# Final residual add moved from an SBUF load-and-add to an accumulating DMA onto the output, with the planner and semaphores adapted

A Trainium2 kernel in raw Bass, reviewed for correctness before it was run.

## The reference

~~~python
import numpy as np
import jax
import jax.numpy as jnp
def _softmax(x, axis=-1):
    return jax.nn.softmax(x, axis=axis)
def _gelu(x):
    return jax.nn.gelu(x, approximate=True)
def _silu(x):
    return jax.nn.silu(x)
def _sigmoid(x):
    return jax.nn.sigmoid(x)
def _layernorm(x, axis=-1, eps=1e-05):
    m = jnp.mean(x, axis=axis, keepdims=True)
    v = jnp.var(x, axis=axis, keepdims=True)
    return (x - m) / jnp.sqrt(v + eps)
def _scatter_add(tgt, idx, src, axis=0):
    return tgt.at[idx].add(src)
def _segment_sum(src, seg, n):
    return jax.ops.segment_sum(src, seg, n)
kernel_name = 'mk_macaron_d1_jaxref_r4_0ed17a'
def setup_inputs(seed: int=0):
    np.random.seed(seed)
    _w = jnp.asarray
    def _L0_attn_setup():
        import jax, jax.numpy as jnp
        from jax import lax
        import numpy as np
        EPS = 1e-05
        def _rms(v, w):
            return v * lax.rsqrt(jnp.mean(v * v, axis=-1, keepdims=True) + EPS) * w
        def _selective_scan(u, delta, A, Bm, Cm, D, gate):
            Bsz, I, L = u.shape
            N = A.shape[1]
            def step(s, inp):
                u_t, d_t, B_t, C_t = inp
                dA = jnp.exp(d_t[..., None] * A)
                dBu = d_t[..., None] * B_t[:, None, :] * u_t[..., None]
                s = dA * s + dBu
                y = jnp.einsum('bin,bn->bi', s, C_t)
                return (s, y)
            xs = (u.transpose(2, 0, 1), delta.transpose(2, 0, 1), Bm.transpose(1, 0, 2), Cm.transpose(1, 0, 2))
            s0 = jnp.zeros((Bsz, I, N), u.dtype)
            _, ys = lax.scan(step, s0, xs)
            y = ys.transpose(1, 2, 0) + D[:, None] * u
            return y * jax.nn.silu(gate)
        key = jax.random.key(seed)
        ks = jax.random.split(key, 13)
        H, I, N, K, R = (512, 1024, 16, 4, 128)
        B, L = (2, 512)
        sc = lambda d: 1.0 / np.sqrt(d)
        return {'x': jax.random.normal(ks[0], (B, L, H), jnp.float32), 'W_in': jax.random.normal(ks[1], (2 * I, H), jnp.float32) * sc(H), 'conv_w': jax.random.normal(ks[2], (I, K), jnp.float32) * sc(K), 'conv_b': jax.random.normal(ks[3], (I,), jnp.float32) * 0.01, 'Wx': jax.random.normal(ks[4], (R + 2 * N, I), jnp.float32) * sc(I), 'dt_ln_w': jnp.ones((R,), jnp.float32), 'b_ln_w': jnp.ones((N,), jnp.float32), 'c_ln_w': jnp.ones((N,), jnp.float32), 'Wdt': jax.random.normal(ks[5], (I, R), jnp.float32) * sc(R), 'dt_bias': jax.random.normal(ks[6], (I,), jnp.float32) * 0.1 - 4.0, 'A': -jax.random.uniform(ks[7], (I, N), jnp.float32, 0.5, 16.0), 'D': jnp.ones((I,), jnp.float32), 'Wout': jax.random.normal(ks[8], (H, I), jnp.float32) * sc(I)}
    _L0_attn_in = _L0_attn_setup()
    def _L0_ffn_setup():
        import jax, jax.numpy as jnp
        import numpy as np
        HIDDEN = 512
        INTER = 1408
        B, S = (2, 512)
        def _ternary(key, shape):
            return jax.random.randint(key, shape, -1, 2).astype(jnp.float32)
        key = jax.random.key(seed)
        ks = jax.random.split(key, 7)
        x = jax.random.normal(ks[0], (B, S, HIDDEN), dtype=jnp.float32)
        gate_w = _ternary(ks[1], (INTER, HIDDEN))
        up_w = _ternary(ks[2], (INTER, HIDDEN))
        down_w = _ternary(ks[3], (HIDDEN, INTER))
        gate_s = jax.random.uniform(ks[4], (INTER,), minval=0.01, maxval=0.1, dtype=jnp.float32)
        up_s = jax.random.uniform(ks[5], (INTER,), minval=0.01, maxval=0.1, dtype=jnp.float32)
        down_s = jax.random.uniform(ks[6], (HIDDEN,), minval=0.01, maxval=0.1, dtype=jnp.float32)
        return {'x': x, 'gate_w': gate_w, 'up_w': up_w, 'down_w': down_w, 'gate_s': gate_s, 'up_s': up_s, 'down_s': down_s}
    _L0_ffn_in = _L0_ffn_setup()
    _d = {'L0_attn_x': _L0_attn_in['x'], 'L0_attn_W_in': _L0_attn_in['W_in'], 'L0_attn_conv_w': _L0_attn_in['conv_w'], 'L0_attn_conv_b': _L0_attn_in['conv_b'], 'L0_attn_Wx': _L0_attn_in['Wx'], 'L0_attn_dt_ln_w': _L0_attn_in['dt_ln_w'], 'L0_attn_b_ln_w': _L0_attn_in['b_ln_w'], 'L0_attn_c_ln_w': _L0_attn_in['c_ln_w'], 'L0_attn_Wdt': _L0_attn_in['Wdt'], 'L0_attn_dt_bias': _L0_attn_in['dt_bias'], 'L0_attn_A': _L0_attn_in['A'], 'L0_attn_D': _L0_attn_in['D'], 'L0_attn_Wout': _L0_attn_in['Wout'], 'L0_ffn_gate_w': _L0_ffn_in['gate_w'], 'L0_ffn_up_w': _L0_ffn_in['up_w'], 'L0_ffn_down_w': _L0_ffn_in['down_w'], 'L0_ffn_gate_s': _L0_ffn_in['gate_s'], 'L0_ffn_up_s': _L0_ffn_in['up_s'], 'L0_ffn_down_s': _L0_ffn_in['down_s']}
    _x0 = _d['L0_attn_x']
    _d['L0_attn_x'] = jax.random.normal(jax.random.fold_in(jax.random.key(seed), 1), (4, 1024, 512), dtype=_x0.dtype)
    del _x0
    return _d
def reference(L0_attn_x, L0_attn_W_in, L0_attn_conv_w, L0_attn_conv_b, L0_attn_Wx, L0_attn_dt_ln_w, L0_attn_b_ln_w, L0_attn_c_ln_w, L0_attn_Wdt, L0_attn_dt_bias, L0_attn_A, L0_attn_D, L0_attn_Wout, L0_ffn_gate_w, L0_ffn_up_w, L0_ffn_down_w, L0_ffn_gate_s, L0_ffn_up_s, L0_ffn_down_s):
    def _L0_attn_ref(x, W_in, conv_w, conv_b, Wx, dt_ln_w, b_ln_w, c_ln_w, Wdt, dt_bias, A, D, Wout):
        import jax, jax.numpy as jnp
        from jax import lax
        import numpy as np
        EPS = 1e-05
        def _rms(v, w):
            return v * lax.rsqrt(jnp.mean(v * v, axis=-1, keepdims=True) + EPS) * w
        def _selective_scan(u, delta, A, Bm, Cm, D, gate):
            Bsz, I, L = u.shape
            N = A.shape[1]
            def step(s, inp):
                u_t, d_t, B_t, C_t = inp
                dA = jnp.exp(d_t[..., None] * A)
                dBu = d_t[..., None] * B_t[:, None, :] * u_t[..., None]
                s = dA * s + dBu
                y = jnp.einsum('bin,bn->bi', s, C_t)
                return (s, y)
            xs = (u.transpose(2, 0, 1), delta.transpose(2, 0, 1), Bm.transpose(1, 0, 2), Cm.transpose(1, 0, 2))
            s0 = jnp.zeros((Bsz, I, N), u.dtype)
            _, ys = lax.scan(step, s0, xs)
            y = ys.transpose(1, 2, 0) + D[:, None] * u
            return y * jax.nn.silu(gate)
        proj = jnp.einsum('blh,oh->bol', x, W_in)
        h, gate = jnp.split(proj, 2, axis=1)
        I = h.shape[1]
        K = conv_w.shape[1]
        conv = lax.conv_general_dilated(h, conv_w[:, None, :], window_strides=(1,), padding=[(K - 1, 0)], dimension_numbers=('NCH', 'OIH', 'NCH'), feature_group_count=I)
        h = jax.nn.silu(conv + conv_b[None, :, None])
        ssm_p = jnp.einsum('bil,oi->blo', h, Wx)
        R = Wdt.shape[1]
        N = A.shape[1]
        ts, Bm, Cm = jnp.split(ssm_p, [R, R + N], axis=-1)
        ts = _rms(ts, dt_ln_w)
        Bm = _rms(Bm, b_ln_w)
        Cm = _rms(Cm, c_ln_w)
        dt = jnp.einsum('blr,ir->bil', ts, Wdt)
        delta = jax.nn.softplus(dt + dt_bias[None, :, None])
        y = _selective_scan(h, delta, A, Bm, Cm, D, gate)
        return jnp.einsum('bil,hi->blh', y, Wout)
    def _L0_ffn_ref(x, gate_w, up_w, down_w, gate_s, up_s, down_s):
        import jax, jax.numpy as jnp
        import numpy as np
        HIDDEN = 512
        INTER = 1408
        B, S = (2, 512)
        def _ternary(key, shape):
            return jax.random.randint(key, shape, -1, 2).astype(jnp.float32)
        b, s, h = x.shape
        xf = x.reshape(b * s, h)
        g = jnp.einsum('th,ih->ti', xf, gate_w) * gate_s
        u = jnp.einsum('th,ih->ti', xf, up_w) * up_s
        hdn = jax.nn.silu(g) * u
        out = jnp.einsum('ti,hi->th', hdn, down_w) * down_s
        return out.reshape(b, s, -1)
    x = L0_attn_x
    x = x + 0.5 * _L0_ffn_ref(_layernorm(x, axis=-1), L0_ffn_gate_w, L0_ffn_up_w, L0_ffn_down_w, L0_ffn_gate_s, L0_ffn_up_s, L0_ffn_down_s)
    x = x + _L0_attn_ref(_layernorm(x, axis=-1), L0_attn_W_in, L0_attn_conv_w, L0_attn_conv_b, L0_attn_Wx, L0_attn_dt_ln_w, L0_attn_b_ln_w, L0_attn_c_ln_w, L0_attn_Wdt, L0_attn_dt_bias, L0_attn_A, L0_attn_D, L0_attn_Wout)
    x = x + 0.5 * _L0_ffn_ref(_layernorm(x, axis=-1), L0_ffn_gate_w, L0_ffn_up_w, L0_ffn_down_w, L0_ffn_gate_s, L0_ffn_up_s, L0_ffn_down_s)
    return x
_drawn_inputs = setup_inputs
def setup_inputs(seed=0):
    import zlib
    import numpy as np
    out = dict(_drawn_inputs(seed))
    spreads = {'L0_attn_dt_ln_w': (1.0, 0.6),
     'L0_attn_b_ln_w': (1.0, 0.6),
     'L0_attn_c_ln_w': (1.0, 0.6),
     'L0_attn_D': (1.0, 0.2)}
    factors = {'L0_attn_conv_b': 8.0, 'L0_attn_dt_bias': 49.936, 'L0_attn_Wx': 8.0, 'L0_attn_Wdt': 8.0}
    for name, (base, spread) in spreads.items():
        noise = np.random.default_rng([zlib.crc32(name.encode()), seed]).standard_normal(out[name].shape)
        drawn = base * np.exp(spread * noise) if base else spread * noise
        out[name] = jnp.asarray(drawn.astype(out[name].dtype))
    for name, factor in factors.items():
        out[name] = (out[name] * factor).astype(out[name].dtype)
    return out
~~~

## The kernel before

This version passed the check below.

Parts that the change does not touch are left out, as marked.

~~~python
from contextlib import ExitStack
import numpy as np
import concourse.bass as bass
from concourse import mybir
P = 128
TC = 512
NCH = 8
H = 512
NI = 8
N = 16
J = 11
R = 128
XW = R + 2 * N
HALO = 3
SLOTS = 3
NT = 2
NM = 6 - NT
CUT = 2
LAG = 3
SHARED = (4, 8, 12)
DIRECT = (0, 1, 2)
EARLY = ("ffn", "prep_in")
DEPTH0 = 3
OPENING = (("ffn1", 0), ("prep_in", 0), ("dt0", 0), ("dt1", 0), ("gates", 0), ("dt2", 0), ("dt3", 0),
           ("ffn1", 1), ("prep_in", 1), ("ffn1", 2), ("dt0", 1), ("dt1", 1), ("dt2", 1), ("dt3", 1),
           ("prep_in", 2), ("ffn1", 3), ("dt0", 2), ("dt1", 2))
CLOSING = (("dt1", 7), ("post", 5), ("dt2", 7), ("post", 6), ("dt3", 7), ("ffn2", 5), ("ffn2", 6),
           ("post", 7), ("ffn2", 7))
ROUND = (("ffn1", 0), ("dt1", 1), ("dt2", 1), ("post", LAG), ("dt3", 1), ("prep_in", 0), ("ffn2", LAG),
         ("dt0", 0))
KIND = dict(ffn1=0, prep_in=1, ffn2=2)
GU, DN, WIN, WO = 0, 2 * J, 3 * J, 3 * J + 16
NPIECE = 3 * J + 16 + 8
EPS = 1e-5
F32 = mybir.dt.float32
F32R = mybir.dt.float32r
ALU = mybir.AluOpType
ACT = mybir.ActivationFunctionType
C_GS, C_US, C_DS, C_CW, C_CB, C_DTB, C_D, C_A = 0, 11, 22, 26, 58, 66, 74, 82
C_TLN = 210
NCONST = 211
H_GS, H_US, H_DS, H_CW, H_CB = 0, 11, 22, 26, 58
PARTS = ((0, 0), (0, 1), (1, 0))
HALF = ((0, 0), (0, 1))
FIRST = {
    "pe": dict(l=0, t=0, m=1),
    "act": dict(l=0, z=1, m=1, c=1, t=3, s=4, d=5),
    "dve": dict(l=0, z=1, m=1, c=1, d=2, t=3, s=4),
    "pool": dict(l=0, m=1, c=1, d=2, t=3, s=4),
    "sp": {},
}
SPARE = {("pe", "t"): 0.4, ("act", "t"): 0.0, ("pool", "t"): 0.0, ("act", "s"): 0.0, ("pool", "s"): 0.0}
MARGIN = 0.3
DWELL = 12.0
ISSUE, LAND = 0.42, 2.5
LATE = {"pe": 0.3, "act": 0.13, "dve": 0.13, "pool": 0.15}
PEF = 1.12
class Unit:
    def __init__(self, kind, c=None):
        self.kind = kind
        self.c = c
class Lane:
    def __init__(self, e):
        self.e = e
        self.past = {}
    def wait_ge(self, *events):
        for sem, value in events:
            if self.past.get(sem, 0) < value:
                self.past[sem] = value
                self.e.wait_ge(sem, value)
def width(ap):
    n = 1
    for d in ap.shape[1:]:
        n *= d
    return n
class Sketch:
    def __init__(self, eng):
        self.eng = eng
        self.begin()
    def begin(self):
        self.events, self.time, self.up, self.table = [], 0.0, None, None
    def wait_ge(self, *events):
        self.events += events
    def then_inc(self, sem, by):
        self.up = sem, by
    def took(self, n, more=0.0):
        if self.eng == "act":
            self.time += 0.17 + n / 1200.0 + more
        elif self.eng == "dve":
            self.time += 0.09 + n / 960.0 + more
        else:
            self.time += 0.08 + n / 455.0 + more
        return self
    def matmul(self, out, a, b, is_transpose=False, **k):
        self.time += PEF * (0.107 if is_transpose else max(width(out) / 2400.0, 0.107))
        return self
    def activation(self, out, a, f, bias=None, scale=None, **k):
        if f == ACT.Ln:
            self.table = "ln"
        elif f in (ACT.Tanh, ACT.Exp):
            self.table = "tanh"
        return self.took(width(out), 0.1 if f == ACT.Identity and scale is not None else 0.0)
    def tensor_scalar(self, out, *a, **k):
        return self.took(width(out))
# ... lines 105 to 111 left out
        return self.took(16)
    def tensor_reduce(self, out, a, *k):
        return self.took(width(a))
    def tensor_tensor(self, out, a, b, op):
        return self.took(80 * width(out) if op == ALU.pow else width(out))
    def scalar_tensor_tensor(self, out, *a, **k):
        return self.took(width(out), 0.06)
    def tensor_tensor_scan(self, out, a, b, init, *k):
        return self.took(2 * width(out), 0.0 if init == 0.0 else 0.06)
    def dma_start(self, out, a):
        size = 4
        for d in out.shape:
            size *= d
        self.time += size / 370e3
        return self
class Plan:
    def __init__(self):
        self.reach, self.now, self.clock, self.owner = {}, {}, {}, {}
        self.table, self.switched, self.dma = None, 0.0, 0.0
    def order(self, threads):
        heads, out = {}, {eng: [] for eng in threads}
        for eng, those in threads.items():
            rank = FIRST[eng]
            heads[eng] = []
# ... lines 136 to 139 left out
        while any(heads.values()):
            best = None
            for eng, those in heads.items():
                free = self.clock.get(eng, 0.0)
                for h in those:
                    name, rank, s, _ = h
                    spare = 0.0 if eng == "sp" or name == "z" else SPARE.get((eng, name), MARGIN)
                    at = free
                    for sem, value in s.events:
                        r = self.reach.get((sem, value)) if self.now.get(sem, 0) >= value else None
                        if r is None:
                            break
                        at = max(at, r + (0.0 if self.owner[sem] == eng else spare))
                    else:
                        cost = at
                        if eng == "act" and s.table and self.table and s.table != self.table:
                            cost = max(cost, self.switched + (DWELL if s.table == "ln" and name != "l" else 0.0))
                        cost += 0.01 * rank
                        if best is None or cost < best[0]:
                            best = cost, at, eng, h
            assert best is not None, "the threads wait for each other"
            _, at, eng, h = best
            name, _, s, _ = h
            out[eng].append(name)
            if eng == "sp":
                self.clock[eng] = at + ISSUE
                self.dma = max(self.dma, at + ISSUE) + s.time
                end = max(self.dma, at) + LAND
            else:
                if eng == "act" and s.table:
                    if self.table and s.table != self.table:
                        at += 1.3
                        self.switched = at
                    self.table = s.table
                end = at + s.time
                self.clock[eng] = end
                end += LATE[eng]
            if s.up is not None:
                sem, by = s.up
                n = self.now.get(sem, 0)
                self.now[sem] = n + by
                self.owner[sem] = None if eng == "sp" else eng
                self.reach[sem, n + by] = max(end, self.reach.get((sem, n), 0.0))
            if not self.ahead(h):
                heads[eng].remove(h)
        return out
    def ahead(self, h):
        h[2].begin()
        return next(h[3], "end") != "end"
class Soft:
    pass
class Book:
    def __init__(self, sems, light):
# ... lines 193 to 201 left out
        self.free, self.sfree = {}, {}
        self.norm_out, self.rows_in, self.rows_out = {}, {}, {}
        self.direct = {}
        self.early = {}
        self.following = None
        self.slot_free = [()] * SLOTS
        self.slot_at = 0
        self.ring_tok = {}
        self.first_half = True
        self.small = None
        self.check = None
        self.stores = []
        self.scans, self.turns = 0, 0
        self.first_stage()
# ... lines 216 to 229 left out
    def raw_load(self, n):
# ... lines 231 to 235 left out
        return k, u.there
    def staged(self, kind, n, slot, k, there, before, late=False):
        u = self.add("z", Unit(kind))
        u.n, u.slot, u.k, u.there, u.before, u.late = n, slot, k, there, before, late
# ... lines 240 to 310 left out
    def stats(self, tt, there):
# ... lines 312 to 315 left out
        return u.mv
    def norm(self, s, c, mv):
        u = self.add("l", Unit("norm", c))
        u.s, u.mv = s, mv
# ... lines 320 to 378 left out
    def ffn(self, one, c, within=None):
        S = self.S
# ... lines 381 to 391 left out
        for j in range(J):
# ... lines 393 to 398 left out
            u.th_before = self.get(("th", u.q))
            if not self.light:
                self.slot_free[u.slot] += (u.gate,)
            if opened is not None:
                done.append(self.lift(opened, "hd", j - 1))
            u.aa = self.up(S.v_aa)
# ... lines 405 to 417 left out
        self.free["xT"] = (u.up,)
        if not first:
            self.next_xT("ffn")
        if one:
            self.tail(J, DN, "down", done, "x", "x2", 1, c)
        else:
            self.tail(J, DN, "down", done, "x3", "out", None, c)
    def lift(self, of, name, k):
        u = self.add("m", Unit("lift"))
        u.h, u.k, u.hd, u.before = of.h, k, of.hd, self.get("act")
        u.hi = self.up(self.S.a_hi)
        u.lo = self.up(self.S.g_lo)
        self.free["hd", of.h] = (u.hi, u.lo)
        return u.hi, u.lo
    def tail(self, nk, piece, kind, ready, src, dst, s, c, middle=None):
        S = self.S
        there = None
        if not self.first_half:
            there = self.rows_load(src, c, self.get("tb4") + self.rows_out.get((src, c), ()))
        one = self.light and nk == J
        at_end = dst == "out" and c == NCH - 1
        banks = [self.bank() for tt in range(4)]
        for k in range(nk):
            if middle and k == 4:
                middle()
            u = self.add("m", Unit("down", c))
            u.half = k % 2 if one else 0
# ... lines 445 to 449 left out
            u.bank = [b for b, _ in banks]
            u.bank_before = [free for _, free in banks]
            u.pe = [self.up(S.p_down) for tt in range(4)] if u.end else [self.up(S.p_down)]
            if u.half == 1 or not one or u.end:
                self.slot_free[slot] += (u.pe[-1],)
        self.free["act"] = (u.pe[-1],)
        v = self.add("m", Unit("settle", c))
        v.scaled, v.at_end, v.bank, v.pe, v.there = kind == "down", at_end, u.bank, u.pe, there
        v.before, v.out, v.sum, v.kept = self.get("tb0"), [], [], []
        v.dst = dst
        for tt in range(4):
            v.out.append(self.up(S.v_out))
            if v.scaled:
                v.sum.append(self.up(S.v_sum if at_end and tt % 2 else S.g_sum))
            else:
                v.sum.append(v.out[-1])
            self.bank_free[v.bank[tt]] = (v.out[tt],)
            if at_end:
                v.kept.append(self.up(S.st_x, 16))
            if dst != "out":
                mv = self.stats(tt, v.sum[tt])
        if not at_end:
            v.kept.append(self.up(S.st_x, 16))
        self.add("x_out", v)
        if at_end:
            self.stores.append(v.kept[-1])
            return
        if v.scaled:
            self.free["tb0"] = (v.sum[3],)
        self.rows_out[dst, c] = (v.kept[0],)
        self.free["tb4"] = (v.kept[0],)
        if dst == "out":
            self.stores.append(v.kept[0])
        else:
            xn = self.norm(s, c, mv)
            if (s == 1 and c in DIRECT) or (s == 2 and c == NCH - 1):
                self.direct[s, c] = xn
    def prep_in(self, c):
        S = self.S
        xT = self.turn(self.direct[1, c], "tb") if c in DIRECT else self.ready_xT((1, c))
        if c + 1 < NCH:
            self.pre_norm(c + 1)
        if c in DIRECT:
            self.prefetch(0)
        even = c % 2 == 0
        if not even:
            u = self.add("c", Unit("halo", c))
            u.saved, u.before = self.saved, self.get("hfix")
            u.terms = self.up(S.g_halo, 3)
            u.sum = [self.up(S.g_halo) for k in range(3)]
            self.halo = u.sum[-1]
            self.free["hsave"] = (u.sum[-1],)
        else:
            self.saved = [None] * NI
# ... lines 504 to 507 left out
        for i in range(NI):
# ... lines 509 to 518 left out
            if even:
                u.edge_before = self.get("hsave")
                u.edge = self.saved[i] = self.up(S.v_save)
            else:
                self.free["hfix"] = (u.tap0,)
# ... lines 524 to 545 left out
    def conv_end(self, u, keys):
        S = self.S
# ... lines 548 to 560 left out
    def gate(self, c, i, xT):
        S = self.S
# ... lines 563 to 588 left out
    def close_x(self):
# ... lines 590 to 592 left out
        S = self.S
# ... lines 594 to 617 left out
    def dt0(self, c):
        S = self.S
# ... lines 620 to 654 left out
    def soft_start(self, c, part):
        S = self.S
# ... lines 657 to 716 left out
    def post(self, c):
        S = self.S
# ... lines 719 to 769 left out
    def scan(self, c):
        S = self.S
# ... lines 772 to 858 left out
    def first_stage(self):
        S = self.S
# ... lines 861 to 895 left out
    def main(self):
# ... lines 897 to 936 left out
        for kind, c in order:
# ... lines 938 to 950 left out
            self.following = None
            if later and later[0][0] in KIND and later[0] not in in_place:
                self.following = KIND[later[0][0]], later[0][1]
            within = {j: (lambda k=k, m=m: self.stage(k, m)) for j, (k, m) in inner.get((kind, c), {}).items()}
            self.stage(kind, c, within)
    def stage(self, kind, c, within=None):
        if kind == "ffn1":
            self.ffn(True, c, within)
        elif kind == "ffn2":
            self.ffn(False, c)
        elif kind == "prep_in":
            self.prep_in(c)
# ... lines 963 to 966 left out
        elif kind == "post":
            self.post(c)
        elif c or kind != "dt1":
            self.softplus(c, int(kind[2]))
def macaron(nc, x_in, wp_in, wx_in, wdt_in, const_in, lnw_in, ds_in, ident_in, out):
    ctx = ExitStack()
    with ctx:
        def sb(name, shape, dt=F32):
            return ctx.enter_context(nc.sbuf_tensor(name, shape, dt))
        def dram(name, shape, dt=F32):
            return nc.dram_tensor(name, shape, dt).ap()
        def sem(name):
            return ctx.enter_context(nc.semaphore(name))
        def sems(name, n):
            return [sem(f"{name}{i}") for i in range(n)]
        wsp = dram("wsp", [NPIECE, P, 2, 512])
        xn_d = [dram(f"xn{s}_d", [NCH * TC, H]) for s in range(3)]
        x2_d = dram("x2_d", [NCH * TC, H])
        x3_d = dram("x3_d", [NCH * TC, H])
        u_d = dram("u_d", [NCH, NI, P, TC])
        sg_d = dram("sg_d", [NCH, NI, P, TC])
        dl_d = dram("dl_d", [NCH, NI, P, TC])
        du_d = dram("du_d", [NCH, NI, P, TC])
        b_d = dram("b_d", [NCH, N, TC])
        y_d = dram("y_d", [NCH * TC, NI * P])
        wring = sb("wring", [P, SLOTS, 2, 512], F32R)
        wxs = sb("wxs", [P, 2, NI, XW], F32R)
        wdts = sb("wdts", [P, 2, NI * P], F32R)
# ... lines 995 to 1000 left out
        hd = sb("hd", [P, 3, TC])
        tb = sb("tb", [P, 8, TC])
        tsT = sb("tsT", [P, 2, TC], F32R)
        ssb = sb("ssb", [P, 4, XW])
# ... lines 1005 to 1008 left out
        st = sb("st", [P, 4, 6])
        mv = sb("mv", [P, 4, 2])
        ve = sb("ve", [P, 4])
        rs = sb("rs", [P, 4])
# ... lines 1013 to 1035 left out
        pm = [ctx.enter_context(nc.psum_tensor(f"pm{i}", [P, 512], F32)) for i in range(NM)]
        pa = [ctx.enter_context(nc.psum_tensor(f"pa{i}", [P, 512], F32)) for i in range(2)]
        pt = [ctx.enter_context(nc.psum_tensor(f"pt{i}", [P, 512], F32)) for i in range(NT)]
        parts = sbuf[:, 1:3, :, :].rearrange("p a (b c) n -> p (a b) c n", c=2)
        S = Unit("semaphores")
        S.p_turn, S.p_gate, S.p_up, S.p_down = sem("p_turn"), sem("p_gate"), sem("p_up"), sem("p_down")
        S.p_in, S.p_gt, S.p_x, S.p_ts, S.p_bt = sem("p_in"), sem("p_gt"), sem("p_x"), sem("p_ts"), sem("p_bt")
        S.p_dt, S.p_yt, S.p_sc, S.p_flag = sem("p_dt"), sem("p_yt"), sem("p_sc"), sem("p_flag")
        S.a_piece, S.a_small, S.a_xhi, S.a_th, S.a_hi = sem("a_piece"), sem("a_small"), sem("a_xhi"), sem("a_th"), sem("a_hi")
        S.a_xn, S.a_tap, S.a_cth, S.a_chi, S.a_gth = sem("a_xn"), sem("a_tap"), sem("a_cth"), sem("a_chi"), sem("a_gth")
        S.a_ss, S.a_sq, S.a_ts, S.a_tshi, S.a_bt = sem("a_ss"), sem("a_sq"), sem("a_ts"), sem("a_tshi"), sem("a_bt")
        S.a_dtx, S.a_exp, S.a_carry, S.a_cmul = sem("a_dtx"), sem("a_exp"), sem("a_carry"), sem("a_cmul")
        S.v_const, S.v_piece, S.v_small, S.v_flag = sem("v_const"), sem("v_piece"), sem("v_small"), sem("v_flag")
        S.v_st, S.v_mv, S.v_xlo, S.v_aa, S.v_hd = sem("v_st"), sem("v_mv"), sem("v_xlo"), sem("v_aa"), sem("v_hd")
        S.v_out, S.v_sum, S.v_save, S.v_tap, S.v_u = sem("v_out"), sem("v_sum"), sem("v_save"), sem("v_tap"), sem("v_u")
        S.v_g, S.v_tslo, S.v_yu, S.v_yg = sem("v_g"), sem("v_tslo"), sem("v_yu"), sem("v_yg")
        S.v_scan, S.v_cmac = sem("v_scan"), sem("v_cmac")
        S.g_const, S.g_one, S.g_ve, S.g_rs, S.g_nb = sem("g_const"), sem("g_one"), sem("g_ve"), sem("g_rs"), sem("g_nb")
        S.g_lo, S.g_sum, S.g_halo, S.g_clo = sem("g_lo"), sem("g_sum"), sem("g_halo"), sem("g_clo")
        S.g_xs, S.g_rr, S.g_bc, S.g_bn, S.g_ct = sem("g_xs"), sem("g_rr"), sem("g_bc"), sem("g_bn"), sem("g_ct")
        S.g_dbu, S.g_cadd = sem("g_dbu"), sem("g_cadd")
        for name in ("l", "d"):
            s = Soft()
            s.abs, s.exp, s.one, s.one2 = sem(f"s{name}_abs"), sem(f"s{name}_exp"), sem(f"s{name}_one"), sem(f"s{name}_one2")
            s.q, s.relu, s.ln, s.l = sem(f"s{name}_q"), sem(f"s{name}_relu"), sem(f"s{name}_ln"), sem(f"s{name}_l")
            s.d, s.du = sem(f"s{name}_d"), sem(f"s{name}_du")
            if name == "l":
                S.soft_l = s
            else:
                S.soft_d = s
        S.l_const, S.l_x, S.l_xn, S.l_ud, S.l_wd = sem("l_const"), sem("l_x"), sem("l_xn"), sem("l_ud"), sem("l_wd")
        S.l_w, S.l_wx, S.l_raw, S.l_late = sems("l_w", SLOTS), sems("l_wx", 2), sems("l_raw", 4), sems("l_late", 4)
        S.l_u, S.l_g, S.l_y = sems("l_u", 5), sems("l_g", 5), sems("l_y", 2)
        S.l_dl, S.l_du, S.l_b = sems("l_dl", 4), sems("l_du", 4), sems("l_b", 2)
        S.st_x, S.st_xn, S.st_g, S.st_b = sem("st_x"), sem("st_xn"), sem("st_g"), sem("st_b")
        S.st_dl, S.st_du = sem("st_dl"), sem("st_du")
        S.st_u, S.st_y, S.st_p, S.st_q = sems("st_u", 3), sems("st_y", 2), sems("st_p", 4), sems("st_q", 4)
        def col(i, n=1):
            return cst[:, i:i + n]
        def hc(i):
            return csh[:, i:i + 1]
        def rows(d, c):
            return d[c * TC:(c + 1) * TC, :].rearrange("(t p) h -> p t h", p=P)
        dram_rows = dict(x=x_in, x2=x2_d, x3=x3_d, out=out)
        conv_row = aa[:, 0, :], aa[:, 1, :], th[:, 0, :]
        soft_row = dict(spX=spx[:, :, :], spE=spe[:, :, :], spW=spw[:, :, :],
                        spX1=acc[:, 0:2, :], spE1=acc[:, 2:4, :], spW1=sbuf[:, 2, 0:2, :])
        post_u = [th[:, q, :] for q in range(2)] + [act[:, 0, k, :].bitcast(F32) for k in range(NI, J)]
        post_g = [aa[:, q, :] for q in range(2)] + [act[:, 1, k, :].bitcast(F32) for k in range(NI, J)]
        y_rows = xT[:, :, :, :].bitcast(F32)
        small_m = NI * XW // 2
        small_stage = [b[:, :, :].rearrange("p a n -> p (a n)")[:, 0:small_m] for b in (dls, dus)]
        wx_flat = wxs[:, :, :, :].rearrange("p a k n -> p a (k n)")
# ... lines 1089 to 1093 left out
        def staged_in(u):
            return tb[:, u.k, :] if u.late else sbuf[:, 0, u.k, :]
        def staged_out(u):
            return parts[:, u.slot, :, :].bitcast(F32R) if u.kind == "part" else wring[:, u.slot, :, :]
# ... lines 1098 to 1101 left out
        def post_bank(u):
            return dict(pm=pm, pt=pt, pa=pa)[u.ps][u.bank]
        def pe_main(units):
            def program(q, e):
                for u in units:
                    if u.kind == "turn":
                        src = tb if u.src == "tb" else xnb
                        for k in range(4):
                            q.wait_ge(u.there, *u.bank_before[k])
                            for t in range(4):
                                ins = e.matmul(pm[u.bank[k]][:, t * P:(t + 1) * P], src[:, t, k * P:(k + 1) * P],
                                               ident[:, :], is_transpose=True, start=True, stop=True)
                                if t == 3:
                                    ins.then_inc(S.p_turn, 1)
# ... lines 1116 to 1171 left out
                    elif u.kind == "dt0":
# ... lines 1173 to 1180 left out
                        e.matmul(pm[u.bank2][:, 0:P], bn[:, :, :].rearrange("p a b -> p (a b)"), ident[:, :],
                                 is_transpose=True, start=True, stop=True).then_inc(S.p_bt, 1)
                        yield
                    elif u.kind == "dt":
# ... lines 1185 to 1214 left out
        def pe_flag(units):
            def program(q, e):
                for u in units:
                    if u.kind == "flag":
                        q.wait_ge(u.any, u.one)
                        e.matmul(pt[0][0:1, 0:1], lored[:, 1:2], lored[:, 2:3], start=True,
                                 stop=True).then_inc(S.p_flag, 1)
                        yield
            return program
# ... lines 1224 to 1373 left out
        def act_pieces(units):
            def program(q, e):
                for u in units:
# ... lines 1377 to 1390 left out
                    elif u.kind == "split_dt":
                        q.wait_ge(u.scaled)
                        e.activation(wdts[:, 0, :], wd_stage, ACT.Copy).then_inc(S.a_small, 1)
                        yield
            return program
        def dve_main(units):
            def program(q, e):
                for u in units:
# ... lines 1399 to 1411 left out
                                               ALU.mult, ALU.mult).then_inc(S.v_hd, 1)
                        yield
                    elif u.kind == "settle":
                        for tt in range(4):
                            if u.scaled:
                                q.wait_ge(u.pe[tt], *u.before)
                                e.tensor_tensor(tb[:, tt, :], pm[u.bank[tt]][:, :], dsb[:, :],
                                                ALU.mult).then_inc(S.v_out, 1)
                                yield
                                if u.at_end and tt % 2:
                                    q.wait_ge(u.out[tt], u.there)
                                    e.tensor_tensor(tb[:, 4 + tt, :], tb[:, tt, :], tb[:, 4 + tt, :],
                                                    ALU.add).then_inc(S.v_sum, 1)
                                    yield
                            else:
                                q.wait_ge(u.pe[tt], u.there)
                                e.scalar_tensor_tensor(tb[:, 4 + tt, :], pm[u.bank[tt]][:, :], 0.5, tb[:, 4 + tt, :],
                                                       ALU.mult, ALU.add).then_inc(S.v_out, 1)
                                yield
                    elif u.kind == "gate":
                        q.wait_ge(u.th, *u.hd_before)
                        e.scalar_tensor_tensor(hd[:, 2, :], th[:, 1, :], 1.0, pm[u.bank][:, :], ALU.add,
                                               ALU.mult).then_inc(S.v_g, 1)
# ... lines 1435 to 1449 left out
        def dve_conv(units):
            def program(q, e):
                for u in units:
                    if u.kind == "in":
                        a, x, i = conv_row[u.key], pm[u.bank], u.i
                        q.wait_ge(u.tap0)
                        if not u.halo:
                            q.wait_ge(*u.edge_before)
                            e.tensor_copy(hsave[:, i, 0:HALO], x[:, TC - HALO:TC]).then_inc(S.v_save, 1)
                            yield
                        for k in range(1, 4):
                            if k > 1:
                                q.wait_ge(u.tap[k - 2])
                            e.scalar_tensor_tensor(a[:, k:TC], x[:, 0:TC - k], hc(H_CW + 4 * i + 3 - k), a[:, k:TC],
                                                   ALU.mult, ALU.add).then_inc(S.v_tap, 1)
                            yield
                    elif u.kind == "conv_end":
                        q.wait_ge(u.th, *u.h_before)
                        e.scalar_tensor_tensor(hd[:, u.h, :], pm[u.bank][:, :], 1.0, conv_row[u.key], ALU.add,
                                               ALU.mult).then_inc(S.v_u, 1)
                        yield
            return program
# ... lines 1472 to 1488 left out
        def dve_small(units):
            def program(q, e):
                for u in units:
                    if u.kind == "stats":
                        q.wait_ge(u.there)
                        e.bn_stats(st[:, u.tt, :], tb[:, 4 + u.tt, :]).then_inc(S.v_st, 1)
                        yield
                        q.wait_ge(u.st, *u.before)
                        e.bn_aggr(mv[:, u.tt, :], st[:, u.tt, :]).then_inc(S.v_mv, 1)
                        yield
                    elif u.kind[:4] == "soft":
# ... lines 1500 to 1527 left out
        def dve_pieces(units):
            def program(q, e):
                for u in units:
# ... lines 1531 to 1553 left out
                    elif u.kind == "flag":
                        q.wait_ge(u.check)
                        e.tensor_reduce(lored[:, 0:1], losum[:, :], mybir.AxisListType.X, ALU.add).then_inc(S.v_flag, 1)
                        yield
                        q.wait_ge(u.sum)
                        e.tensor_scalar(lored[:, 1:2], lored[:, 0:1], 0.0, None, ALU.is_gt).then_inc(S.v_flag, 1)
                        yield
# ... lines 1561 to 1576 left out
            return program
        def pool_main(units):
            def program(q, e):
                for u in units:
                    if u.kind == "lift":
                        q.wait_ge(u.hi)
                        e.tensor_tensor(act[:, 1, u.k, :], hd[:, u.h, :], act[:, 0, u.k, :],
                                        ALU.subtract).then_inc(S.g_lo, 1)
                        yield
                    elif u.kind == "settle" and u.scaled:
                        for tt in range(4):
                            if u.at_end and tt % 2:
                                continue
                            q.wait_ge(u.out[tt])
                            if u.there:
                                q.wait_ge(u.there)
                            e.tensor_tensor(tb[:, 4 + tt, :], tb[:, tt, :], tb[:, 4 + tt, :],
                                            ALU.add).then_inc(S.g_sum, 1)
                            yield
            return program
        def pool_conv(units):
            taps = csh[:, H_CW:H_CW + 4 * NI].rearrange("p (i k) -> p i k", k=4)
            bias = csh[:, H_CB:H_CB + NI].rearrange("p (i k) -> p i k", k=1)
            at = {3: 0, 2: 4, 1: 6}
            def program(q, e):
                for u in units:
                    if u.kind == "halo":
                        q.wait_ge(*u.saved, *u.before)
                        for k in (3, 2, 1):
                            e.tensor_tensor(hfix[:, :, at[k]:at[k] + k], hsave[:, :, HALO - k:HALO],
                                            taps[:, :, 3 - k:4 - k].broadcast_to([P, NI, k]),
                                            ALU.mult).then_inc(S.g_halo, 1)
# ... lines 1609 to 1611 left out
                        yield
                        q.wait_ge(u.sum[0])
                        e.tensor_tensor(hfix[:, :, 0:1], hfix[:, :, 0:1], hfix[:, :, 6:7], ALU.add).then_inc(S.g_halo, 1)
                        yield
                        q.wait_ge(u.sum[1])
                        e.tensor_tensor(hfix[:, :, 0:HALO], hfix[:, :, 0:HALO], bias.broadcast_to([P, NI, HALO]),
                                        ALU.add).then_inc(S.g_halo, 1)
# ... lines 1619 to 1643 left out
        def pool_small(units):
            lw = lnw[:, :].rearrange("p (a n) -> p a n", a=2)
            def program(q, e):
                for u in units:
                    if u.kind == "norm":
                        q.wait_ge(u.mv, *u.nb_before)
                        e.tensor_scalar(nb[:, :], mv[:, :, 0], -1.0, 0.0, ALU.mult, ALU.add)
                        yield
                        e.tensor_scalar(ve[:, :], mv[:, :, 1], 1.0, EPS, ALU.mult, ALU.add).then_inc(S.g_ve, 1)
                        yield
                        q.wait_ge(u.ve)
# ... lines 1655 to 1728 left out
        def sp_setup(units):
            def program(q, e):
                for u in units:
                    if u.kind == "consts":
                        for dst, src in ((cst[:, :], const_in), (ident[:, :], ident_in),
                                         (lnw[:, :], lnw_in.broadcast_to([P, 2 * N])),
                                         (dsb[:, :], ds_in.broadcast_to([P, H]))):
                            e.dma_start(dst, src).then_inc(S.l_const, 16)
                            yield
                    elif u.kind == "split_x":
# ... lines 1739 to 1751 left out
        def sp_late(units):
            def program(q, e):
                for u in units:
                    q.wait_ge(*u.before)
                    e.dma_start(tb[:, u.k, :], wp_in[u.n]).then_inc(S.l_late[u.k], 16)
                    yield
            return program
# ... lines 1759 to 1783 left out
        def sp_x_in(units):
            def program(q, e):
                for u in units:
                    q.wait_ge(*u.before)
                    e.dma_start(tb[:, 4:8, :], rows(dram_rows[u.kind], u.c)).then_inc(S.l_x, 16)
                    yield
            return program
        def sp_x_out(units):
            def program(q, e):
                for u in units:
                    dst = dram_rows[u.dst]
                    if u.at_end:
                        for tt in range(4):
                            q.wait_ge(u.sum[tt])
                            at = u.c * TC + tt * P
                            e.dma_start(dst[at:at + P, :], tb[:, 4 + tt, :]).then_inc(S.st_x, 16)
                            yield
                    else:
                        q.wait_ge(u.sum[3])
                        e.dma_start(rows(dst, u.c), tb[:, 4:8, :]).then_inc(S.st_x, 16)
                        yield
            return program
        def sp_xn_out(units):
            def program(q, e):
                for u in units:
                    q.wait_ge(u.xn)
                    e.dma_start(rows(xn_d[u.s], u.c), tb[:, 0:4, :]).then_inc(S.st_xn, 16)
                    yield
            return program
        def sp_xn_in(units):
            def program(q, e):
                for u in units:
                    q.wait_ge(*u.before)
                    e.dma_start(xnb[:, :, :], rows(xn_d[u.s], u.c)).then_inc(S.l_xn, 16)
                    yield
            return program
# ... lines 1820 to 1852 left out
        def sp_d_out(units):
            def program(q, e):
                for u in units:
                    q.wait_ge(u.d)
                    e.dma_start(two_blocks(dl_d, u.c, u.i0), spx[:, :, :]).then_inc(S.st_dl, 16)
                    yield
                    q.wait_ge(u.du)
                    e.dma_start(two_blocks(du_d, u.c, u.i0), spw[:, :, :]).then_inc(S.st_du, 16)
                    yield
            return program
# ... lines 1863 to 1883 left out
        def sp_y_out(units):
            def program(q, e):
                for u in units:
                    q.wait_ge(u.sum[3])
                    e.dma_start(rows(y_d[:, u.ig * 512:(u.ig + 1) * 512], u.c), acc[:, :, :]).then_inc(S.st_y[u.ig], 16)
                    yield
            return program
        def sp_y_in(units):
            def program(q, e):
                for u in units:
                    q.wait_ge(*u.before)
                    e.dma_start(y_rows[:, u.g, :, :], rows(y_d[:, u.g * 512:(u.g + 1) * 512], u.c)).then_inc(S.l_y[u.g], 16)
                    yield
            return program
# ... lines 1898 to 1940 left out
        def run(e, eng):
            lane = Lane(e)
            take(lane, e, first[eng], order["first"][eng])
            lane.wait_ge(books[True].flag)
            v = e.value_load(flag[0:1, 0:1].bitcast(mybir.dt.int32))
            past = dict(lane.past)
            with e.If(v == 0):
                take(lane, e, rest[True][eng], order[True][eng])
                if eng == "sp":
                    lane.wait_ge(*books[True].stores)
            lane.past = past
            with e.Else():
                take(lane, e, rest[False][eng], order[False][eng])
                if eng == "sp":
                    lane.wait_ge(*books[False].stores)
        @block.sync
        def _(e):
# ... lines 1958 to 1970 left out
def _cols(v, n):
    return np.ascontiguousarray(np.asarray(v).reshape(n, P).T)
def _pieces(w, rows, kk):
    return np.asarray(w).reshape(rows, P, kk, P).transpose(0, 3, 2, 1).reshape(rows, P, kk * P)
def kernel(**inputs):
# ... lines 1976 to 1997 left out
    args = [nc.dram_tensor(k, v.shape, mybir.dt.from_np(v.dtype), kind="ExternalInput").ap()
            for k, v in arrays.items()]
    out = nc.dram_tensor("out", [NCH * TC, H], F32, kind="ExternalOutput").ap()
# ... lines 2001 to 2004 left out
~~~

## The change

The second residual sum `x3` is now stored straight into `out`, and the last feed-forward stage adds its scaled result there with a DMA issued from Pool using `accum_op=ALU.add`. This removes the `x3_d` scratch tensor, the reload of `x3` into `tb[:, 4:8]`, and the Pool and DVE adds of that stage. A new semaphore `ac_out` counts these DMAs, and `Plan` learns to cost a DMA that an engine other than SP issues.

~~~diff
--- before.py
+++ after.py
@@ -51,9 +51,9 @@
 }
 SPARE = {("pe", "t"): 0.4, ("act", "t"): 0.0, ("pool", "t"): 0.0, ("act", "s"): 0.0, ("pool", "s"): 0.0}
 MARGIN = 0.3
 DWELL = 12.0
-ISSUE, LAND = 0.42, 2.5
+ISSUE, ISSUE_POOL, LAND = 0.42, 1.0, 2.5
 LATE = {"pe": 0.3, "act": 0.13, "dve": 0.13, "pool": 0.15}
 PEF = 1.12
 class Unit:
     def __init__(self, kind, c=None):
@@ -77,9 +77,9 @@
     def __init__(self, eng):
         self.eng = eng
         self.begin()
     def begin(self):
-        self.events, self.time, self.up, self.table = [], 0.0, None, None
+        self.events, self.time, self.up, self.table, self.moves = [], 0.0, None, None, False
     def wait_ge(self, *events):
         self.events += events
     def then_inc(self, sem, by):
         self.up = sem, by
@@ -117,13 +117,14 @@
     def scalar_tensor_tensor(self, out, *a, **k):
         return self.took(width(out), 0.06)
     def tensor_tensor_scan(self, out, a, b, init, *k):
         return self.took(2 * width(out), 0.0 if init == 0.0 else 0.06)
-    def dma_start(self, out, a):
+    def dma_start(self, out, a, **k):
         size = 4
         for d in out.shape:
             size *= d
         self.time += size / 370e3
+        self.moves = True
         return self
 class Plan:
     def __init__(self):
         self.reach, self.now, self.clock, self.owner = {}, {}, {}, {}
@@ -160,10 +161,10 @@
             assert best is not None, "the threads wait for each other"
             _, at, eng, h = best
             name, _, s, _ = h
             out[eng].append(name)
-            if eng == "sp":
-                self.clock[eng] = at + ISSUE
+            if s.moves:
+                self.clock[eng] = at + (ISSUE if eng == "sp" else ISSUE_POOL)
                 self.dma = max(self.dma, at + ISSUE) + s.time
                 end = max(self.dma, at) + LAND
             else:
                 if eng == "act" and s.table:
@@ -177,9 +178,9 @@
             if s.up is not None:
                 sem, by = s.up
                 n = self.now.get(sem, 0)
                 self.now[sem] = n + by
-                self.owner[sem] = None if eng == "sp" else eng
+                self.owner[sem] = None if s.moves else eng
                 self.reach[sem, n + by] = max(end, self.reach.get((sem, n), 0.0))
             if not self.ahead(h):
                 heads[eng].remove(h)
         return out
@@ -431,9 +432,10 @@
         return u.hi, u.lo
     def tail(self, nk, piece, kind, ready, src, dst, s, c, middle=None):
         S = self.S
         there = None
-        if not self.first_half:
+        adds = dst == "out"
+        if not self.first_half and not adds:
             there = self.rows_load(src, c, self.get("tb4") + self.rows_out.get((src, c), ()))
         one = self.light and nk == J
         at_end = dst == "out" and c == NCH - 1
         banks = [self.bank() for tt in range(4)]
@@ -455,36 +457,35 @@
         self.free["act"] = (u.pe[-1],)
         v = self.add("m", Unit("settle", c))
         v.scaled, v.at_end, v.bank, v.pe, v.there = kind == "down", at_end, u.bank, u.pe, there
         v.before, v.out, v.sum, v.kept = self.get("tb0"), [], [], []
-        v.dst = dst
+        v.dst, v.adds = dst, adds
+        v.out_before = self.rows_out.get(("x3", c), ())
         for tt in range(4):
             v.out.append(self.up(S.v_out))
-            if v.scaled:
-                v.sum.append(self.up(S.v_sum if at_end and tt % 2 else S.g_sum))
+            if v.scaled and not adds:
+                v.sum.append(self.up(S.g_sum))
             else:
                 v.sum.append(v.out[-1])
             self.bank_free[v.bank[tt]] = (v.out[tt],)
             if at_end:
-                v.kept.append(self.up(S.st_x, 16))
+                v.kept.append(self.up(S.ac_out, 16))
             if dst != "out":
                 mv = self.stats(tt, v.sum[tt])
         if not at_end:
-            v.kept.append(self.up(S.st_x, 16))
+            v.kept.append(self.up(S.ac_out if adds else S.st_x, 16))
+        if adds:
+            self.stores.append(v.kept[-1])
+            self.free["tb0"] = (v.kept[-1],)
+            return
         self.add("x_out", v)
-        if at_end:
-            self.stores.append(v.kept[-1])
-            return
         if v.scaled:
             self.free["tb0"] = (v.sum[3],)
         self.rows_out[dst, c] = (v.kept[0],)
         self.free["tb4"] = (v.kept[0],)
-        if dst == "out":
-            self.stores.append(v.kept[0])
-        else:
-            xn = self.norm(s, c, mv)
-            if (s == 1 and c in DIRECT) or (s == 2 and c == NCH - 1):
-                self.direct[s, c] = xn
+        xn = self.norm(s, c, mv)
+        if (s == 1 and c in DIRECT) or (s == 2 and c == NCH - 1):
+            self.direct[s, c] = xn
     def prep_in(self, c):
         S = self.S
         xT = self.turn(self.direct[1, c], "tb") if c in DIRECT else self.ready_xT((1, c))
         if c + 1 < NCH:
@@ -981,9 +982,8 @@
             return [sem(f"{name}{i}") for i in range(n)]
         wsp = dram("wsp", [NPIECE, P, 2, 512])
         xn_d = [dram(f"xn{s}_d", [NCH * TC, H]) for s in range(3)]
         x2_d = dram("x2_d", [NCH * TC, H])
-        x3_d = dram("x3_d", [NCH * TC, H])
         u_d = dram("u_d", [NCH, NI, P, TC])
         sg_d = dram("sg_d", [NCH, NI, P, TC])
         dl_d = dram("dl_d", [NCH, NI, P, TC])
         du_d = dram("du_d", [NCH, NI, P, TC])
@@ -1046,9 +1046,9 @@
         S.a_ss, S.a_sq, S.a_ts, S.a_tshi, S.a_bt = sem("a_ss"), sem("a_sq"), sem("a_ts"), sem("a_tshi"), sem("a_bt")
         S.a_dtx, S.a_exp, S.a_carry, S.a_cmul = sem("a_dtx"), sem("a_exp"), sem("a_carry"), sem("a_cmul")
         S.v_const, S.v_piece, S.v_small, S.v_flag = sem("v_const"), sem("v_piece"), sem("v_small"), sem("v_flag")
         S.v_st, S.v_mv, S.v_xlo, S.v_aa, S.v_hd = sem("v_st"), sem("v_mv"), sem("v_xlo"), sem("v_aa"), sem("v_hd")
-        S.v_out, S.v_sum, S.v_save, S.v_tap, S.v_u = sem("v_out"), sem("v_sum"), sem("v_save"), sem("v_tap"), sem("v_u")
+        S.v_out, S.v_save, S.v_tap, S.v_u = sem("v_out"), sem("v_save"), sem("v_tap"), sem("v_u")
         S.v_g, S.v_tslo, S.v_yu, S.v_yg = sem("v_g"), sem("v_tslo"), sem("v_yu"), sem("v_yg")
         S.v_scan, S.v_cmac = sem("v_scan"), sem("v_cmac")
         S.g_const, S.g_one, S.g_ve, S.g_rs, S.g_nb = sem("g_const"), sem("g_one"), sem("g_ve"), sem("g_rs"), sem("g_nb")
         S.g_lo, S.g_sum, S.g_halo, S.g_clo = sem("g_lo"), sem("g_sum"), sem("g_halo"), sem("g_clo")
@@ -1067,17 +1067,17 @@
         S.l_w, S.l_wx, S.l_raw, S.l_late = sems("l_w", SLOTS), sems("l_wx", 2), sems("l_raw", 4), sems("l_late", 4)
         S.l_u, S.l_g, S.l_y = sems("l_u", 5), sems("l_g", 5), sems("l_y", 2)
         S.l_dl, S.l_du, S.l_b = sems("l_dl", 4), sems("l_du", 4), sems("l_b", 2)
         S.st_x, S.st_xn, S.st_g, S.st_b = sem("st_x"), sem("st_xn"), sem("st_g"), sem("st_b")
-        S.st_dl, S.st_du = sem("st_dl"), sem("st_du")
+        S.st_dl, S.st_du, S.ac_out = sem("st_dl"), sem("st_du"), sem("ac_out")
         S.st_u, S.st_y, S.st_p, S.st_q = sems("st_u", 3), sems("st_y", 2), sems("st_p", 4), sems("st_q", 4)
         def col(i, n=1):
             return cst[:, i:i + n]
         def hc(i):
             return csh[:, i:i + 1]
         def rows(d, c):
             return d[c * TC:(c + 1) * TC, :].rearrange("(t p) h -> p t h", p=P)
-        dram_rows = dict(x=x_in, x2=x2_d, x3=x3_d, out=out)
+        dram_rows = dict(x=x_in, x2=x2_d, x3=out)
         conv_row = aa[:, 0, :], aa[:, 1, :], th[:, 0, :]
         soft_row = dict(spX=spx[:, :, :], spE=spe[:, :, :], spW=spw[:, :, :],
                         spX1=acc[:, 0:2, :], spE1=acc[:, 2:4, :], spW1=sbuf[:, 2, 0:2, :])
         post_u = [th[:, q, :] for q in range(2)] + [act[:, 0, k, :].bitcast(F32) for k in range(NI, J)]
@@ -1417,13 +1417,8 @@
                                 q.wait_ge(u.pe[tt], *u.before)
                                 e.tensor_tensor(tb[:, tt, :], pm[u.bank[tt]][:, :], dsb[:, :],
                                                 ALU.mult).then_inc(S.v_out, 1)
                                 yield
-                                if u.at_end and tt % 2:
-                                    q.wait_ge(u.out[tt], u.there)
-                                    e.tensor_tensor(tb[:, 4 + tt, :], tb[:, tt, :], tb[:, 4 + tt, :],
-                                                    ALU.add).then_inc(S.v_sum, 1)
-                                    yield
                             else:
                                 q.wait_ge(u.pe[tt], u.there)
                                 e.scalar_tensor_tensor(tb[:, 4 + tt, :], pm[u.bank[tt]][:, :], 0.5, tb[:, 4 + tt, :],
                                                        ALU.mult, ALU.add).then_inc(S.v_out, 1)
@@ -1582,12 +1577,21 @@
                         q.wait_ge(u.hi)
                         e.tensor_tensor(act[:, 1, u.k, :], hd[:, u.h, :], act[:, 0, u.k, :],
                                         ALU.subtract).then_inc(S.g_lo, 1)
                         yield
+                    elif u.kind == "settle" and u.adds:
+                        if u.at_end:
+                            for tt in range(4):
+                                q.wait_ge(u.out[tt], *u.out_before)
+                                at = u.c * TC + tt * P
+                                e.dma_start(out[at:at + P, :], tb[:, tt, :], accum_op=ALU.add).then_inc(S.ac_out, 16)
+                                yield
+                        else:
+                            q.wait_ge(u.out[3], *u.out_before)
+                            e.dma_start(rows(out, u.c), tb[:, 0:4, :], accum_op=ALU.add).then_inc(S.ac_out, 16)
+                            yield
                     elif u.kind == "settle" and u.scaled:
                         for tt in range(4):
-                            if u.at_end and tt % 2:
-                                continue
                             q.wait_ge(u.out[tt])
                             if u.there:
                                 q.wait_ge(u.there)
                             e.tensor_tensor(tb[:, 4 + tt, :], tb[:, tt, :], tb[:, 4 + tt, :],
@@ -1791,18 +1795,11 @@
         def sp_x_out(units):
             def program(q, e):
                 for u in units:
                     dst = dram_rows[u.dst]
-                    if u.at_end:
-                        for tt in range(4):
-                            q.wait_ge(u.sum[tt])
-                            at = u.c * TC + tt * P
-                            e.dma_start(dst[at:at + P, :], tb[:, 4 + tt, :]).then_inc(S.st_x, 16)
-                            yield
-                    else:
-                        q.wait_ge(u.sum[3])
-                        e.dma_start(rows(dst, u.c), tb[:, 4:8, :]).then_inc(S.st_x, 16)
-                        yield
+                    q.wait_ge(u.sum[3])
+                    e.dma_start(rows(dst, u.c), tb[:, 4:8, :]).then_inc(S.st_x, 16)
+                    yield
             return program
         def sp_xn_out(units):
             def program(q, e):
                 for u in units:
~~~

## The check

The check is the build for the chip, then a run in the instruction-level simulator with its race detector on. The run must end, and the outputs must be finite and agree with the reference within bounds. The ways it can end:

A. it passes
B. a data race: two accesses to the same memory (SBUF, PSUM or DRAM) that nothing orders, a PSUM bank conflict among them
C. a semaphore race: a wait that different increments can meet, or an increment or clear that is not ordered with a wait and can change what the wait sees
D. deadlock or hang: instructions wait on each other for ever, whether the build finds the cycle, the simulator stops, or the run times out
E. NaN or inf turns up in an output or on the way
F. wrong values: finite, but they differ from the reference by more than the check allows
G. a read of memory that was never written or still holds another tile's data, or an access out of bounds
H. the build refuses the kernel: no space, an operand or instruction that the hardware rules do not allow, or a check of the builder such as low-precision accumulation
I. the chip stops the program with an error

## The review, before the run

**`out` in DRAM: store, then accumulate.** SP writes the rows of chunk c in `sp_x_out`, because `dram_rows` maps `x3` to `out`. Pool then reads and rewrites the same rows. The order comes from `v.out_before = self.rows_out.get(("x3", c), ())`, which Pool waits on in both branches. The post tail sets that entry to its `st_x` event. `post c` precedes `ffn2 c` in `ROUND` and in `CLOSING`, so the tuple is not empty when it is read.

The DMA skill page says an accumulate loses updates if another access to the same bytes lands in between. Here the full `st_x` count is awaited, and chunks touch disjoint rows. The four last DMAs use `at = u.c * TC + tt * P`, which matches `"(t p) h -> p t h"`. No one reads `x3` any more; the norm works from `tb[:, 4:8]`.

**`st_x` counts.** Each remaining tail makes one store of +16. The next store needs a reload of `tb4`, and that reload waits on `self.free["tb4"] = (v.kept[0],)`. The stores are therefore serial, and only one increment can meet Pool's wait.

**`ac_out` counts.** Chunks 0 to 6 give 16 to 112, and chunk 7 gives four more, ending at 176. `kept[-1]` is the total, so four DMAs in flight cannot satisfy it early. SP's final waits are 16, 32, …, 112, 176. Chunk 7 cannot start before 112 because the reuse of `tb0` waits on it.

**`tb[:, 0:4]`.** DVE writes it, and the Pool DMA now reads it until `ac_out`. `self.free["tb0"] = (v.kept[-1],)` records this. The next feed-forward settle waits through `*u.before` before its DVE write.

Another writer is the norm's ACT write after a post. That wait lies in lines not shown. Before the change, the `tb4` reload chain would also have ordered a norm after the previous ffn2's reads, and that chain is now gone. The hidden wait is still needed elsewhere. `post 5` and `post 6` are adjacent tails in `CLOSING`, and the first one's `xn` store reads `tb0` with nothing else to hold back the second norm. An explicit `tb0` wait must therefore exist in the version that passed. This place deserves the least trust.

**`tb[:, 4:8]`.** ffn2 no longer touches it. The new neighbours are the `pre_norm` in `prep_in` followed by ffn1, or post followed by post, and the latter already existed. The ACT read in the norm must already have been covered, because post followed by the ffn2 reload needed the same protection.

**DVE to Pool.** A non-final chunk waits `u.out[3]`, the fourth in-order `v_out`, which covers all four rows. The final chunk waits each `u.out[tt]`.

**Removed parts.** `v_sum` is gone from both `tail` and `dve_main`. `g_sum` is counted only for `v.scaled and not adds`, and the Pool branch for `u.adds` comes first, so increments match. ffn2 units no longer enter `x_out`, so the missing `out` key is never looked up. The semaphore total is unchanged.

**Planner.** `s.moves` is reset in `begin`. An SP step without a DMA would hit `LATE["sp"]` and fail, but every visible SP step has a DMA. Pool's waits are events in the plan, so the emitted order is feasible and a cycle would trip the assertion.

**Build rules.** The DMA page allows accumulation only from GpSimd, and the code uses Pool. Source and destination are both F32, so there is no cast. One DMA moves 512 runs of 2 KiB, far from any descriptor limit. The descriptor scratch must still be reserved, and the construction of `nc` is not shown.

**Numerics.** The DMA adds `pm * dsb` to `x3` in fp32, the same sum as before.

Chances: A 0.83, B 0.06, C 0.02, D 0.02, E 0.01, F 0.02, G 0.01, H 0.03, I 0.00.

Forecast: A

## The result

The version passed the check. It also gave the right result on a Trainium2 chip.

## Which parts matter

Each of these was run through the same check:

- the change without its part at lines 1421 to 1804 (from `if u.at_end and tt % 2:`) of the kernel before: was refused by the build ("AssertionError: the threads wait for each other /   line 2001, in kernel: macaron(nc, *args, out) /   line 1933, in macaron: order[light] = plan.order(rest[light])")

## Why

**Output rows, store then accumulate.** SP writes the rows of chunk c because `dram_rows` now has `x3=out`. Pool later reads and rewrites the same rows with `accum_op=ALU.add`. The DMA page of the Trainium skill says that nothing holds the destination between an accumulate's read and its write, so the earlier write must have completed first.

That order is `v.out_before = self.rows_out.get(("x3", c), ())`, which Pool waits on in both branches. The post stage fills the entry from `st_x`, and in `ROUND` and `CLOSING` `post` c comes before `ffn2` c. The weak point is the default `()`: a wrong key would drop the wait silently and could leave two unordered accesses to `out`. That slip was not run.

**`st_x` values.** One semaphore serves all row stores. Each later store follows a reload of `tb[:, 4:8]`, which waits on `self.free["tb4"] = (v.kept[0],)`. Two stores therefore cannot be in flight together and fill each other's count.

**`tb[:, 0:4]`.** The accumulating DMA reads it after DVE wrote it, until its `ac_out` count has arrived. The region is released by `self.free["tb0"] = (v.kept[-1],)`, a completion count of `ac_out`. Releasing at `v.out[3]` instead would free it while the DMA may still be reading; that slip was not run. When the next settle is a feed-forward one, it picks the event up through `v.before` and waits with `*u.before`; the DVE code of a post settle writes `tb[:, 4:8]` and has no such wait.

**`ac_out` values.** Chunks 0 to 6 raise it to 112. The four DMAs of chunk 7 raise it to 176. `kept[-1]` names the full total, so no subset of the four can meet that wait.

**Book against programs.** The bookkeeping in `tail` and the engine programs must change together. The build with the part at lines 1421 to 1804 left out was refused with "the threads wait for each other", in `plan.order(rest[light])`. This fits the code: `tail` then counts `ac_out` and hands it to the next user of `tb0`, while no program issues a DMA that raises it. The message names neither the stuck thread nor the semaphore, so this is a reading of the code.

**Numerics and rules.** The addends are still `pm * dsb`, rounded, and `x3`, both in fp32. The same skill page ties accumulation in a DMA to GpSimd, which is the engine used.

**What the evidence does not settle.** The norm after a post writes `tb[:, 0:4]`, and its wait stands in lines left out. The clean pass shows that the accesses were ordered, but not by which line. A run also takes only one side of `e.If(v == 0)`, and which side is not printed. The other side was planned and built, and nothing shows it executed. The runs also do not separate the `out_before` wait or the `tb0` release from the rest of the change.

## On a chip

A simulator pass alone leaves open whether the chip's accumulating DMA, which reads its destination and writes it later (the Trainium skill's page "DMA: Bandwidth & Descriptors"), meets the completed store under real timing. Here the run on a Trainium2 chip also gave the right result. That is consistent with the `st_x` wait doing its work on the branch that run took, and says nothing of the other branch.

## The review in hindsight

The forecast was right. The deciding step was following `out_before` back to the post stage's `st_x` event and then showing that the stores on `st_x` are serial, so that the count can only mean the right store. Counting `ac_out` to 112 and 176 closed the one new semaphore.

One inference was weaker than it was stated. From `post 5` and `post 6` being adjacent tails, the review concluded that "An explicit `tb0` wait must therefore exist in the version that passed." The adjacent posts only prove that the second norm waits for the first `xn` store. A wait on that store's semaphore alone would satisfy this and would not pick up `ac_out` through `free["tb0"]`. The lines that decide it are left out. The review did mark this place as deserving the least trust, and the clean run closes it for the path taken.

The planner remark that "a cycle would trip the assertion" was borne out in kind: the build with the engine-program part left out was refused by exactly that assertion, though by the reading above for a count that nothing raises and not for a cycle.

## What to carry to other kernels

When an add in SBUF becomes an accumulating DMA, check at least two orders: the earlier write of the destination must have completed before the DMA is issued, and the source must stay reserved while the DMA may still be reading it, as here until the DMA's full completion count. The Trainium skill's DMA page states that an accumulate does not hold its destination bytes between its read and its write. Where one part of the code counts semaphores and another raises them, change both together; here the half-made change was refused as threads that wait for each other.
